# A change to a kernel

A Trainium2 kernel in Tile for eight cores. Each change is traced through the code before it is run; then its result is given, and at the end why.

## The inputs

From the reference program:

~~~python
kernel_name = 'mk_prb_d2_jaxref_r8_69645a'
~~~

The reference program's inputs, by name, type and shape, before any split over the cores:

~~~text
L0_attn_x: bfloat16 [4, 256, 512]
L0_attn_Wq: bfloat16 [512, 512]
L0_attn_Wk: bfloat16 [128, 512]
L0_attn_Wv: bfloat16 [128, 512]
L0_attn_Wo: bfloat16 [512, 512]
L0_ffn_W1: bfloat16 [512, 2048]
L0_ffn_fc1_bias: bfloat16 [2048]
L0_ffn_W2: bfloat16 [2048, 512]
L0_ffn_fc2_bias: bfloat16 [512]
L1_attn_w_qkv: bfloat16 [768, 512]
L1_attn_b_qkv: bfloat16 [768]
L1_attn_w_dense: bfloat16 [512, 512]
L1_attn_b_dense: bfloat16 [512]
L1_ffn_w12: bfloat16 [1024, 512]
L1_ffn_b12: bfloat16 [1024]
L1_ffn_w3: bfloat16 [512, 512]
L1_ffn_b3: bfloat16 [512]
~~~

## The kernel

This version passes the check below.

~~~python
import numpy as np
import ml_dtypes
import concourse.bass as bass
from concourse import mybir
BF = mybir.dt.bfloat16
F32 = mybir.dt.float32
I32 = mybir.dt.int32
ACTF = mybir.ActivationFunctionType
ALU = mybir.AluOpType
AX = mybir.AxisListType
GROUPS = [list(range(8))]
NEG = -1e30
Q2_MAX, K2_MAX = 1024.0, 81.0
Q1_MAX, K1_SUM_MAX = 16.0, 324.0
def input_shard_spec():
    all8 = ("core_a", "core_b", "hbm")
    return {
        "L0_attn_x": (("core_a", "core_b"), None, None),
        "L0_attn_Wo": (all8, None),
        "L0_ffn_W1": (None, "hbm"),
        "L0_ffn_fc1_bias": ("hbm",),
        "L0_ffn_W2": ("hbm", None),
        "L1_attn_w_qkv": (all8, None),
        "L1_attn_w_dense": (all8, None),
        "L1_ffn_w12": (all8, None),
        "L1_ffn_w3": (all8, None),
    }
def _tables():
    bf = ml_dtypes.bfloat16
    ident = np.eye(128, dtype=np.float32)
    i = np.arange(128)
    m = np.where(i[:, None] >= i[None, :], 0.0, NEG).astype(np.float32)
    consts = np.concatenate([ident, m, m.T], axis=1).astype(bf)
    inv = 1.0 / (1000000.0 ** (np.arange(0, 16, 2, dtype=np.float32) / 16))
    ang = np.outer(np.arange(256, dtype=np.float32), inv.astype(np.float32))
    emb = np.concatenate([ang, ang], axis=-1)
    sin = np.sin(emb)
    sin[:, 0:8] *= -1.0
    pen = np.where(np.arange(256) < 128, NEG, 0.0)[:, None]
    rope = np.concatenate([np.cos(emb), sin, pen, pen == 0], axis=1).astype(bf)
    return consts, rope
def kernel(tc, ins, outs):
    nc = tc.nc
    consts_np, rope_np = _tables()
    consts_d = nc.inline_tensor(consts_np, name="kconsts")
    rope_d = nc.inline_tensor(rope_np, name="krope")
    with (
        tc.sbuf_pool(name="sb", bufs=1) as sb,
        tc.sbuf_pool(name="wk", bufs=2) as wk,
        tc.psum_pool(name="big", bufs=2) as pbig,
        tc.psum_pool(name="sml", bufs=4) as psml,
        tc.manual_schedule(),
    ):
        _kernel(tc, nc, ins, outs, consts_d, rope_d, sb, wk, pbig, psml)
def _kernel(tc, nc, ins, outs, consts_d, rope_d, sb, wk, pbig, psml):
    V, A, G, PE = nc.vector, nc.scalar, nc.gpsimd, nc.tensor
    def PB(dt=F32, n=512):
        return pbig.tile([128, 2, n], dt, name="pb", tag="pb")
    def PS(dt=F32, n=512):
        return psml.tile([128, n], dt, name="ps", tag="ps")
    def PM(dt=BF, n=512):
        return PS(dt, n)
    def mm(out, lhsT, rhs, start, stop):
        return PE.matmul(out, lhsT=lhsT, rhs=rhs, start=start, stop=stop, skip_group_check=True)
    def T(name, shape, dt=BF):
        return sb.tile(shape, dt, name=name)
    A.preload_act_table_set("natural_log_exp_and_others")
    x_nat = T("x_nat", [128, 2, 512])
    consts = T("consts", [128, 128])
    wkv = T("wkv", [128, 2, 512])
    wq = T("wq", [128, 4, 512])
    x_d = ins["L0_attn_x"][:].rearrange("b t d -> (b t) d")
    nc.sync.dma_start(out=x_nat[:, 0, :], in_=x_d[0:128, :])
    nc.scalar.dma_start(out=x_nat[:, 1, :], in_=x_d[128:256, :])
    nc.sync.dma_start(out=consts[:], in_=consts_d[:, 0:128])
    wo = T("wo", [64, 512])
    nc.sync.dma_start(out=wo[:], in_=ins["L0_attn_Wo"][:, :])
    w1qkv = T("w1qkv", [96, 512])
    nc.scalar.dma_start(out=w1qkv[:], in_=ins["L1_attn_w_qkv"][:, :])
    nc.scalar.dma_start(out=wkv[:, 0, :], in_=ins["L0_attn_Wk"][:, :])
    nc.sync.dma_start(out=wkv[:, 1, :], in_=ins["L0_attn_Wv"][:, :])
    nc.scalar.dma_start(out=wq[:], in_=ins["L0_attn_Wq"][:, :].rearrange("(c p) d -> p c d", p=128))
    zero = T("zero", [128, 512])
    V.memset(zero[:], 0.0)
    eps = T("eps", [128, 1], F32)
    V.memset(eps[:], 1e-5)
    ones = T("ones", [128, 128])
    V.memset(ones[:], 1.0)
    W1 = T("W1", [128, 4, 1024])
    def load_w1(c):
        nc.sync.dma_start(
            out=W1[:, :, c * 512:(c + 1) * 512],
            in_=ins["L0_ffn_W1"][:, c * 512:(c + 1) * 512].rearrange("(k p) f -> p k f", p=128))
    brow = T("brow", [8, 2, 128])
    nc.sync.dma_start(out=brow[:, 0, :], in_=ins["L0_ffn_fc1_bias"][:].rearrange("(t p) -> t p", p=128))
    load_w1(0)
    load_w1(1)
    w12 = T("w12", [128, 512])
    nc.sync.dma_start(out=w12[:], in_=ins["L1_ffn_w12"][:, :])
    w3 = T("w3", [64, 512])
    nc.sync.dma_start(out=w3[:], in_=ins["L1_ffn_w3"][:, :])
    wd = T("wd", [64, 512])
    nc.sync.dma_start(out=wd[:], in_=ins["L1_attn_w_dense"][:, :])
    W2 = T("W2", [128, 8, 512])
    nc.sync.dma_start(out=W2[:], in_=ins["L0_ffn_W2"][:, :].rearrange("(k p) f -> p k f", p=128))
    nc.sync.dma_start(out=brow[:, 1, :], in_=ins["L1_ffn_b12"][:].rearrange("(t p) -> t p", p=128))
    brs = T("brs", [128, 768])
    e0 = T("e0", [128, 128])
    V.memset(e0[:], 0.0)
    V.memset(e0[0:1, :], 1.0)
    tris = T("tris", [128, 256])
    nc.sync.dma_start(out=tris[:], in_=consts_d[:, 128:384])
    pid = nc.partition_id()
    r = pid % 2
    peer = (pid // 2) * 2 + (1 - r)
    rope = T("rope", [128, 34])
    nc.sync.dma_start(out=rope[:], in_=rope_d[bass.ds(r * 128, 128), :])
    ident = consts[:, 0:128]
    tri = tris[:, 0:128]
    triT = tris[:, 128:256]
    def warm(n):
        pw = PM(F32, 256)
        for _ in range(2 * n):
            mm(pw[:], zero[:, 0:128], zero[:, 0:256], True, True)
    warm(5)
    qn = [T(f"qn{l}", [128, 2, 544]) for l in range(2)]
    kn = [T(f"kn{l}", [128, 2, 2, 4, 32]) for l in range(2)]
    vas = [T(f"va{l}", [128, 2, 8, 48]) for l in range(2)]
    oms = [T(f"om{l}", [128, 2, 48]) for l in range(2)]
    def permute(dst, src):
        G.tensor_copy(dst[:].rearrange("p (s a g e) -> p s a g e", s=2, a=2, g=4),
                      src[:].rearrange("p (s g a e) -> p s a g e", s=2, a=2, g=4))
    wop = T("wop", [64, 512])
    wdp = T("wdp", [64, 512])
    send1 = T("send1", [128, 640])
    every1 = T("every1", [128, 8, 640])
    send2 = T("send2", [128, 1024])
    every2 = T("every2", [128, 8, 1024])
    permute(wop, wo)
    def zeros(l):
        G.memset(kn[l][:], 0.0)
        G.memset(qn[l][:], 0.0)
        G.memset(vas[l][:], 0.0)
        G.memset(oms[l][:], 0.0)
        G.memset(oms[l][:, :, 16:32], 1.0)
    zeros(0)
    G.memset(brs[:], 0.0)
    zeros(1)
    G.tensor_copy(wdp[:].rearrange("p (a i g e) -> p a i g e", a=4, i=2, g=2),
                  wd[:].rearrange("p (a g i e) -> p a i g e", a=4, i=2, g=2))
    bb = T("bb", [128, 3, 512])
    for j, nm in enumerate(["L0_ffn_fc2_bias", "L1_attn_b_dense", "L1_ffn_b3"]):
        nc.sync.dma_start(out=bb[:, j, :], in_=ins[nm][:].unsqueeze(0).to_broadcast([128, 512]))
    nc.sync.dma_start(out=brs[0:1, :], in_=ins["L1_attn_b_qkv"][:].unsqueeze(0))
    def qslot(l, s):
        return qn[l][:, s, 0:512].rearrange("p (i g d) -> p i g d", i=4, g=4)
    def rsqrt_cols(var, out):
        lv = wk.tile([128, out.shape[1]], F32, name="lv")
        A.activation(lv[:], var, ACTF.Ln, bias=eps[:])
        A.activation(out, lv[:], ACTF.Exp, scale=-0.5)
    def allgather(dst, src):
        with tc.collective(replica_groups=GROUPS, shared_outs=[dst], sems=1) as cc:
            (recv,) = cc.sems
            inc = cc.remote_dma_broadcast_einops(dst, src, remote_sem=recv, repeat="R p f -> S p R f")
            cc.wait_inc(recv, inc, acquire=[dst])
    st = T("ln_st", [128, 2, 6], F32)
    mv = T("ln_mv", [128, 2, 2], F32)
    for t in range(2):
        V.bn_stats(st[:, t, :], x_nat[:, t, :])
    for t in range(2):
        V.bn_aggr(mv[:, t, :], st[:, t, :])
    rs = T("rs", [128, 2], F32)
    rsqrt_cols(mv[:, :, 1], rs[:])
    A.preload_act_table_set("gelu_apprx_tanh_and_others")
    xn = T("xn0", [128, 2, 512])
    for t in range(2):
        V.tensor_scalar(xn[:, t, :], x_nat[:, t, :], mv[:, t, 0:1], rs[:, t:t + 1], ALU.subtract, ALU.mult)
    wkvT = T("wkvT", [128, 4, 256])
    wqT = T("wqT", [128, 4, 512])
    pt = PB(BF, 640)
    for k in range(4):
        PE.transpose(pt[:, 0, k * 160 + 64:k * 160 + 160], w1qkv[:, k * 128:(k + 1) * 128], ident[0:96, 0:96])
    for k in range(4):
        PE.transpose(pt[:, 0, k * 160:k * 160 + 64], wop[:, k * 128:(k + 1) * 128], ident[0:64, 0:64])
    V.tensor_copy(send1[:], pt[:, 0, :])
    wkv_ps = [PM(), PM()]
    for j in range(2):
        for k in range(4):
            PE.transpose(wkv_ps[j][:, k * 128:(k + 1) * 128], wkv[:, j, k * 128:(k + 1) * 128], ident)
    V.tensor_copy(wkvT[:, :, 0:128], wkv_ps[0][:].rearrange("p (k o) -> p k o", k=4))
    A.copy(wkvT[:, :, 128:256], wkv_ps[1][:].rearrange("p (k o) -> p k o", k=4))
    def prep2():
        pt = PS(BF, 1024)
        for k in range(4):
            PE.transpose(pt[:, k * 128:(k + 1) * 128], w12[:, k * 128:(k + 1) * 128], ident)
        for k in range(4):
            PE.transpose(pt[:, 512 + k * 64:512 + (k + 1) * 64], w3[:, k * 128:(k + 1) * 128], ident[0:64, 0:64])
        for k in range(4):
            PE.transpose(pt[:, 768 + k * 64:768 + (k + 1) * 64], wdp[:, k * 128:(k + 1) * 128], ident[0:64, 0:64])
        V.tensor_copy(send2[:], pt[:])
    xnT = T("xnT", [128, 4, 2, 128])
    for t in range(2):
        pt = PM()
        for k in range(4):
            PE.transpose(pt[:, k * 128:(k + 1) * 128], xn[:, t, k * 128:(k + 1) * 128], ident)
        slot = r if t == 0 else 1 - r
        V.tensor_copy(xnT[:, :, bass.ds(slot, 1), :].rearrange("p k a t -> p k (a t)"),
                      pt[:].rearrange("p (k t) -> p k t", k=4))
    va0, va1 = vas
    nr = T("nr", [128, 48], F32)
    def norms(ps, j, sc):
        sq = T(f"sq{j}", [128, 16, 16], F32)
        A.activation(sq[:].rearrange("p h d -> p (h d)"), ps[:], ACTF.Square, scale=sc)
        sqs.append((sq, j))
    sqs = []
    def reduce_norms():
        sq, j = sqs.pop(0)
        V.tensor_reduce(nr[:, j * 16:(j + 1) * 16], sq[:], AX.X, ALU.add)
    def kproj0():
        pk = PM(F32, 256)
        for t in range(2):
            for k in range(4):
                mm(pk[:, t * 128:(t + 1) * 128], xnT[:, k, t, :], wkvT[:, k, 0:128], k == 0, k == 3)
        V.tensor_copy(kn[0][:, :, :, :, 0:16].rearrange("p t s g d -> p t (s g) d"),
                      pk[:].rearrange("p (t g d) -> p t g d", t=2, g=8))
        norms(pk, 2, (Q2_MAX / K2_MAX) ** 0.5)
    def vproj0():
        pv = PM(F32, 256)
        for t in range(2):
            for k in range(4):
                mm(pv[:, t * 128:(t + 1) * 128], xnT[:, k, t, :], wkvT[:, k, 128:256], k == 0, k == 3)
        V.tensor_copy(va0[:, :, :, 16:32], pv[:].rearrange("p (t g d) -> p t g d", t=2, g=8))
    def qproj0(s):
        pq = PM(F32, 256)
        for k in range(4):
            mm(pq[:], xnT[:, k, 0, :], wqT[:, k, s * 256:(s + 1) * 256], k == 0, k == 3)
        V.tensor_copy(qslot(0, s)[:, :, :, 0:16].rearrange("p i g d -> p g i d"),
                      pq[:].rearrange("p (g i d) -> p g i d", g=4, i=4))
        norms(pq, s, 1.0)
    qTt = [T(f"qT{l}", [128, 2, 4, 128]) for l in range(2)]
    def q_T(l, s, eng):
        pt = PM(BF)
        for i in range(4):
            PE.transpose(pt[:, i * 128:(i + 1) * 128], qn[l][:, s, i * 128:(i + 1) * 128], ident)
        eng(qTt[l][:, s], pt[:].rearrange("p (i t) -> p i t", i=4))
    def k_T(l, slots, dst, eng):
        pt = PM(BF, len(slots) * 256)
        for a, t in enumerate(slots):
            for s in range(2):
                c = (a * 2 + s) * 128
                PE.transpose(pt[:, c:c + 128], kn[l][:, t, s].rearrange("p g d -> p (g d)"), ident)
        eng(dst, pt[:].rearrange("p (a s t) -> p a s t", a=len(slots), s=2))
    kTs = [T(f"kT{l}", [128, 2, 2, 128]) for l in range(2)]
    kT0, kT1 = kTs
    bcf = T("bcf", [128, 8], F32)
    hT = T("hT", [128, 8, 256])
    def ffn_up(*tiles):
        for a in tiles:
            ps = PM(F32, 256)[:]
            for k in range(4):
                mm(ps, W1[:, k, a * 128:(a + 1) * 128], xnT[:, k, :, :].rearrange("p t c -> p (t c)"), k == 0, k == 3)
            A.activation(hT[:, a, :], ps, ACTF.Gelu_apprx_tanh, bias=bcf[:, a:a + 1])
    fsend = T("fsend", [128, 2])
    every_f = T("every_f", [128, 8, 2])
    safe = T("safe", [128, 1], F32)
    def check0():
        big = wk.tile([128, 1], F32, name="big")
        V.tensor_reduce(big[:], nr[:], AX.X, ALU.max)
        V.tensor_scalar(fsend[:, 0:1], big[:], Q2_MAX, None, ALU.is_gt)
    def all_safe(out, bad):
        ps = PM(F32, 8)
        mm(ps[:, 0:1], ones[:], bad, True, True)
        V.tensor_scalar(out, ps[:, 0:1], 0.5, None, ALU.is_lt)
    badk = T("badk", [128, 1])
    def check1():
        big = wk.tile([128, 1], F32, name="big1")
        V.tensor_reduce(big[:], qn[1][:].rearrange("p s (h d) -> p (s h) d", d=32)[:, :, 0:16], AX.XY, ALU.max,
                        apply_absolute_value=True)
        V.scalar_tensor_tensor(fsend[:, 1:2], big[:], Q1_MAX, badk[:], ALU.is_gt, ALU.add)
        allgather(every_f[:], fsend[:])
    def any_bad():
        ps = PM(F32, 16)
        mm(ps[0:1, 0:16], ones[:, 0:1], every_f[:].rearrange("p r c -> p (r c)"), True, True)
        tot = T("tot", [1, 1], F32)
        V.tensor_reduce(tot[:], ps[0:1, 0:16], AX.X, ALU.max)
        fl = T("fl", [1, 1], I32)
        V.tensor_scalar(fl[:], tot[:], 0.5, None, ALU.is_gt)
        return nc.values_load(fl[0:1, 0:1], min_val=0, max_val=1)
    def AV(l, n, last=False):
        s = n // 2
        if last:
            zz, oo = PM(F32, 128)[:], PM(F32, 128)[:]
        else:
            p = PM(F32, 256)
            zz, oo = p[:, 0:128], p[:, 128:256]
        for what, out in ((1, zz), (0, oo)):
            for kt in range(2):
                for par in range(2):
                    cols = slice(16 - 16 * par, 48 - 16 * par)
                    for c in range(4):
                        if l == 0:
                            g = c
                            P = PT0[s][:, n % 2, g, kt, par * 128:(par + 1) * 128]
                        else:
                            g, i = n % 2 * 2 + c % 2, c // 2 * 2 + par
                            P = PT1[:, kt, s, g, i * 128:(i + 1) * 128]
                        w = vas[l][:, kt, s * 4 + g, cols] if what == 0 else oms[l][:, kt, cols]
                        mm(out[c * 32:c * 32 + 32, :], w, P, kt + par == 0, kt + par == 2)
        rz = wk.tile([128, 128], F32, name="rz")
        V.reciprocal(rz[:], zz)
        V.tensor_tensor(ctxT[l][:, n, :], oo, rz[:], ALU.mult)
    def outproj(ps, l, every, ks):
        for k in ks:
            mm(ps[:], ctxT[l][:, k, :], every(k), l == 1 and k == 0, k == 3)
    ctxT = [T(f"ctxT{l}", [128, 4, 128]) for l in range(2)]
    PT0 = [T(f"PT0_{s}", [128, 2, 4, 2, 256]) for s in range(2)]
    PT1 = T("PT1", [128, 2, 2, 4, 512])
    qTs = [[qTt[l][:, s] for s in range(2)] for l in range(2)]
    scale = [0.25, 1.0 / 16]
    def probs0(n, gp):
        s, ip = n // 2, n % 2
        pb = PB()
        for kt in range(2):
            for gg in range(2):
                rows = slice(32 * (gp * 2 + gg), 32 * (gp * 2 + gg) + 32)
                mm(pb[:, gg, kt * 256:(kt + 1) * 256], kT0[rows, kt, s, :],
                   qTs[0][s][rows, ip * 2:ip * 2 + 2, :].rearrange("p i q -> p (i q)"), True, True)
        A.activation(PT0[s][:, ip, gp * 2:gp * 2 + 2, :, :].rearrange("p g k q -> p g (k q)"), pb[:], ACTF.Exp,
                     scale=scale[0])
    def own_mask():
        pb = PB()
        for b in range(2):
            mm(pb[:, b, :].rearrange("p (a k) -> p a k", a=4), ident,
               triT.unsqueeze(1).to_broadcast([128, 4, 128]), True, False)
        return pb
    def probs1(slot, s, gp, pb=None):
        if pb is None:
            pb = PB() if slot else own_mask()
        for ip in range(2):
            for gg in range(2):
                rows = slice(32 * (gp * 2 + gg), 32 * (gp * 2 + gg) + 32)
                mm(pb[:, gg, ip * 256:(ip + 1) * 256], kT1[rows, slot, s, :],
                   qTs[1][s][rows, ip * 2:ip * 2 + 2, :].rearrange("p i q -> p (i q)"), slot == 1, True)
        A.activation(PT1[:, slot, s, gp * 2:gp * 2 + 2, :], pb[:], ACTF.Exp, scale=scale[1])
    def true_max(l):
        for s in range(2):
            for g in range(4):
                rows = slice(32 * g, 32 * g + 32)
                pb = PB()
                for i in range(4):
                    for kt in range(2):
                        out = pb[:, i // 2, (i % 2) * 256 + kt * 128:(i % 2) * 256 + (kt + 1) * 128]
                        if l == 1:
                            mm(out, ident, tri if kt == 0 else rope[:, 32:33].to_broadcast([128, 128]), True, False)
                        mm(out, qTs[l][s][rows, i, :], kTs[l][rows, kt, s, :], l == 0, True)
                nm = wk.tile([128, 4], F32, name="nm")
                V.tensor_reduce(nm[:], pb[:].rearrange("p a (b k) -> p (a b) k", b=2), AX.X, ALU.max, negate=True)
                nms = wk.tile([128, 4], F32, name="nms")
                V.tensor_scalar(nms[:], nm[:], scale[l], None, ALU.mult)
                P = wk.tile([128, 4, 256], BF, name="P")
                for i in range(4):
                    A.activation(P[:, i, :], pb[:, i // 2, (i % 2) * 256:(i % 2) * 256 + 256], ACTF.Exp,
                                 bias=nms[:, i:i + 1], scale=scale[l])
                pt = PB(BF)
                for i in range(4):
                    for kt in range(2):
                        PE.transpose(pt[:, kt, i * 128:(i + 1) * 128], P[:, i, kt * 128:(kt + 1) * 128], ident)
                for kt in range(2):
                    if l == 1:
                        V.tensor_copy(PT1[:, kt, s, g, :], pt[:, kt, :])
                    else:
                        V.tensor_copy(PT0[s][:, :, g, kt, :], pt[:, kt, :].rearrange("p (a c) -> p a c", a=2))
            for ip in range(2):
                AV(l, s * 2 + ip)
    ysend = T("ysend", [128, 512])
    every_y = T("every_y", [128, 8, 512])
    def ffn_down(ps, col, a0, a1, stop=True):
        for a in range(a0, a1):
            mm(ps[:], hT[:, a, col:col + 128], W2[:, a, :], a == 0, a == 7 and stop)
    for kk in range(2):
        pt = PB(BF)
        for k2 in range(2):
            for c in range(4):
                k = kk * 2 + k2
                PE.transpose(pt[:, k2, c * 128:(c + 1) * 128], wq[:, c, k * 128:(k + 1) * 128], ident)
        (A.copy if kk == 0 else V.tensor_copy)(wqT[:, kk * 2:kk * 2 + 2, :], pt[:])
    ps = PM(BF, 8)
    PE.transpose(ps[:, 0:8], brow[0:8, 0, :], ident[0:8, 0:8])
    V.tensor_copy(bcf[:], ps[:, 0:8])
    kproj0()
    ffn_up(0)
    qproj0(0)
    qproj0(1)
    reduce_norms()
    reduce_norms()
    reduce_norms()
    check0()
    ffn_up(1, 2, 3, 4)
    all_safe(safe[:], fsend[:, 0:1])
    times_safe = lambda out, in_: V.tensor_scalar(out, in_, safe[:], None, ALU.mult)
    ffn_up(5, 6)
    q_T(0, 0, times_safe)
    k_T(0, (0, 1), kT0[:], V.tensor_copy)
    ffn_up(7)
    allgather(every1[:], send1[:])
    xb = T("xb", [128, 512], F32)
    G.tensor_tensor(xb[:], x_nat[:, bass.ds(r, 1), :].rearrange("p a f -> p (a f)"), bb[:, 0, :], ALU.add)
    b1 = T("b1", [128, 512], F32)
    G.tensor_tensor(b1[:], bb[:, 1, :], bb[:, 2, :], ALU.add)
    A.preload_act_table_set("natural_log_exp_and_others")
    probs0(0, 0)
    probs0(0, 1)
    q_T(0, 1, times_safe)
    py = PS()
    ffn_down(py, 128, 0, 5)
    probs0(1, 0)
    ffn_down(py, 128, 5, 8)
    V.tensor_copy(ysend[:], py[:])
    allgather(every_y[:], ysend[:])
    probs0(1, 1)
    vproj0()
    AV(0, 0)
    probs0(2, 0)
    prep2()
    allgather(every2[:], send2[:])
    probs0(2, 1)
    AV(0, 1)
    probs0(3, 0)
    py = PS()
    ffn_down(py, 0, 0, 1)
    probs0(3, 1)
    AV(0, 2)
    ffn_down(py, 0, 1, 3, False)
    woT = lambda k: every1[:, :, k * 160:k * 160 + 64]
    AV(0, 3, last=True)
    ffn_down(py, 0, 3, 8, False)
    outproj(py, 0, woT, (0, 1, 2, 3))
    xb2 = T("xb2", [128, 512], F32)
    G.tensor_tensor(xb2[:], xb[:], every_y[:, bass.ds(peer, 1), :].rearrange("p a f -> p (a f)"), ALU.add)
    x1 = T("x1", [128, 512], F32)
    st1 = T("ln_st1", [128, 6], F32)
    mv1 = T("ln_mv1", [128, 2], F32)
    rs1 = T("rs1", [128, 1], F32)
    xn1 = T("xn1", [128, 512])
    xn1T = T("xn1T", [128, 4, 128])
    qkv = T("qkv", [128, 2, 4, 6, 16])
    kvs = T("kvs", [128, 260])
    every_kv = T("every_kv", [128, 8, 260])
    safek = T("safek", [128, 2], F32)
    msk = T("msk", [128, 1], F32)
    G.tensor_copy(msk[:], rope[:, 33:34])
    V.tensor_scalar(oms[1][:, 1, 16:32], oms[1][:, 1, 16:32], msk[:], None, ALU.mult)
    b12 = T("b12", [128, 8])
    ps = PM(BF, 8)
    PE.transpose(ps[:, 0:8], brow[0:8, 1, :], ident[0:8, 0:8])
    V.tensor_copy(b12[:], ps[:, 0:8])
    u = T("u", [128, 512], F32)
    x4T = T("x4T", [128, 4, 128])
    x1p = T("x1p", [128, 512], F32)
    x1b = T("x1b", [128, 512], F32)
    y = T("y", [128, 512])
    ya = [T(f"ya{c}", [128, 8, 256]) for c in range(2)]
    e12 = every2[:, :, 0:512].rearrange("p s (k o) -> p s k o", k=4)
    wdT = lambda k: every2[:, :, 768 + k * 64:768 + (k + 1) * 64]
    out_v = outs[0][:].rearrange("b (h p) d -> p (b h) d", p=128)
    G.memset(kvs[:, 256:260], 0.0)
    clamp = lambda out, in_: V.tensor_scalar(out, in_, Q1_MAX, -Q1_MAX, ALU.min, ALU.max)
    def qkv_mm(out, s0, s1, c0, c1):
        bias = brs[:, s0 * 96:s1 * 96].rearrange("p (g o) -> p g o", o=96)[:, :, c0:c1]
        mm(out, e0[:], bias, True, False)
        for k in range(4):
            mm(out, xn1T[:, k, :], every1[:, s0:s1, k * 160 + 64 + c0:k * 160 + 64 + c1], False, k == 3)
    def rope_to(dst, src, shape, name):
        a, b = shape
        cos = rope[:, 0:16].unsqueeze(1).unsqueeze(1).to_broadcast([128, a, b, 16])
        t1 = wk.tile([128, a, b, 16], BF, name=name + "1")
        t2 = wk.tile([128, a, b, 16], BF, name=name + "2")
        V.tensor_tensor(t1[:], src, cos, ALU.mult)
        for hlf in range(2):
            sin = rope[:, 16 + hlf * 8:24 + hlf * 8].unsqueeze(1).unsqueeze(1).to_broadcast([128, a, b, 8])
            V.tensor_tensor(t2[:, :, :, hlf * 8:hlf * 8 + 8], src[:, :, :, 8 - hlf * 8:16 - hlf * 8], sin, ALU.mult)
        V.tensor_tensor(dst, t1[:], t2[:], ALU.add)
    def rope_q(s):
        rope_to(qslot(1, s)[:, :, :, 0:16].rearrange("p i g d -> p g i d"), qkv[:, s, :, 0:4, :], (4, 4), "rq")
    def ffn1_up(half):
        pg = PS()
        mm(pg[:].rearrange("p (a t) -> p a t", a=4), ident,
           b12[:, half * 4:half * 4 + 4].unsqueeze(2).to_broadcast([128, 4, 128]), True, False)
        for a in range(4):
            for k in range(4):
                mm(pg[:, a * 128:(a + 1) * 128], e12[:, half * 4 + a, k, :], xn1T[:, k, :], False, k == 3)
        return pg
    def layer1(py, fast):
        V.tensor_tensor(x1[:], py[:], xb2[:], ALU.add)
        G.tensor_tensor(x1p[:], x1[:], b1[:], ALU.add)
        if fast:
            masked = [own_mask(), own_mask()]
            warm(3)
        V.bn_stats(st1[:], x1[:])
        V.bn_aggr(mv1[:], st1[:])
        rsqrt_cols(mv1[:, 1:2], rs1[:])
        if fast:
            A.preload_act_table_set("exp_and_others")
        V.tensor_scalar(xn1[:], x1[:], mv1[:, 0:1], rs1[:], ALU.subtract, ALU.mult)
        pt = PM()
        for k in range(4):
            PE.transpose(pt[:, k * 128:(k + 1) * 128], xn1[:, k * 128:(k + 1) * 128], ident)
        V.tensor_copy(xn1T[:], pt[:].rearrange("p (k t) -> p k t", k=4))
        def q_mm(s):
            pq = PM(F32, 256)[:]
            qkv_mm(pq, 4 * s, 4 * s + 4, 0, 64)
            A.copy(qkv[:, s, :, 0:4, :].rearrange("p g a d -> p g (a d)"), pq.rearrange("p (g f) -> p g f", g=4))
        pk = PM(F32, 128)[:]
        qkv_mm(pk, 0, 8, 64, 80)
        A.copy(qkv[:, :, :, 4, :], pk.rearrange("p (s g d) -> p s g d", s=2, g=4))
        ks = wk.tile([128, 1], F32, name="ks")
        junk = wk.tile([128, 128], BF, name="junk")
        A.activation(junk[:], pk, ACTF.Square, accum_out=ks[:])
        q_mm(0)
        pv = PM(F32, 128)
        qkv_mm(pv[:], 0, 8, 80, 96)
        A.copy(kvs[:, 128:256], pv[:])
        rope_to(kvs[:, 0:128].rearrange("p (s g d) -> p s g d", s=2, g=4), qkv[:, :, :, 4, :], (2, 4), "rk")
        V.tensor_scalar(badk[:], ks[:], K1_SUM_MAX, None, ALU.is_gt)
        q_mm(1)
        rope_q(0)
        all_safe(kvs[:, 256:257], badk[:])
        allgather(every_kv[:], kvs[:])
        V.tensor_copy(kn[1][:, 0, :, :, 0:16], kvs[:, 0:128].rearrange("p (s g d) -> p s g d", s=2, g=4))
        G.tensor_copy(va1[:, 0, :, 16:32], kvs[:, 128:256].rearrange("p (g d) -> p g d", g=8))
        cp = clamp if fast else V.tensor_copy
        def cpk(slot):
            if not fast:
                return V.tensor_copy
            return lambda out, in_: V.tensor_scalar(out, in_, safek[:, slot:slot + 1], None, ALU.mult)
        V.tensor_copy(safek[:, 0:1], kvs[:, 256:257])
        q_T(1, 0, cp)
        k_T(1, (0,), kT1[:, 0:1], cpk(0))
        if fast:
            for n in range(2):
                probs1(0, 0, n, masked[n])
        rope_q(1)
        q_T(1, 1, cp)
        pg = [ffn1_up(0)]
        if fast:
            probs1(0, 1, 0)
        V.tensor_copy(kn[1][:, 1, :, :, 0:16],
                      every_kv[:, bass.ds(peer, 1), 0:128].rearrange("p c (s g d) -> p (c s) g d", s=2, g=4))
        V.tensor_copy(safek[:, 1:2], every_kv[:, bass.ds(peer, 1), 256:257].rearrange("p c f -> p (c f)"))
        G.tensor_scalar(va1[:, 1, :, 16:32],
                        every_kv[:, bass.ds(peer, 1), 128:256].rearrange("p c (g d) -> p (c g) d", g=8), msk[:], 1.0,
                        ALU.mult, ALU.mult)
        k_T(1, (1,), kT1[:, 1:2], cpk(1))
        if fast:
            probs1(0, 1, 1)
        A.activation(u[:], pg[0][:], ACTF.Tanh, scale=0.5)
        pg.append(ffn1_up(1))
        if fast:
            probs1(1, 0, 0)
            probs1(1, 0, 1)
            AV(1, 0)
            check1()
        V.scalar_tensor_tensor(u[:], u[:], 1.0, pg[0][:], ALU.add, ALU.mult)
        V.scalar_tensor_tensor(x4T[:].rearrange("p a t -> p (a t)"), u[:], 0.5, pg[1][:], ALU.mult, ALU.mult)
        if fast:
            probs1(1, 1, 0)
            AV(1, 1)
            probs1(1, 1, 1)
        pz = PS()
        for k in range(4):
            mm(pz[:], x4T[:, k, :], every2[:, :, 512 + k * 64:512 + (k + 1) * 64], k == 0, k == 3)
        V.tensor_tensor(x1b[:], pz[:], x1p[:], ALU.add)
        if fast:
            AV(1, 2)
            pz = PS()
            outproj(pz, 1, wdT, (0, 1))
            AV(1, 3, last=True)
            outproj(pz, 1, wdT, (2,))
            warm(1)
            outproj(pz, 1, wdT, (3,))
        else:
            true_max(1)
            pz = PS()
            outproj(pz, 1, wdT, range(4))
        with tc.collective(replica_groups=GROUPS, shared_outs=[ya[0][:], ya[1][:]], sems=2) as cc:
            for c in range(2):
                cs = slice(c * 256, (c + 1) * 256)
                V.tensor_tensor(y[:, cs], pz[:, cs], x1b[:, cs], ALU.add)
                inc = cc.remote_dma_broadcast_einops(ya[c][:], y[:, cs], remote_sem=cc.sems[c], repeat="R p f -> S p R f")
                cc.wait_inc(cc.sems[c], inc, acquire=[ya[c][:]])
        for c in range(2):
            (nc.sync if c == 0 else nc.scalar).dma_start(out=out_v[:, :, c * 256:(c + 1) * 256], in_=ya[c][:])
        return any_bad() if fast else None
    flag = layer1(py, True)
    with tc.If(flag != 0):
        for s in range(2):
            q_T(0, s, V.tensor_copy)
        true_max(0)
        py = PS()
        ffn_down(py, 0, 0, 8, False)
        outproj(py, 0, woT, range(4))
        layer1(py, False)
~~~

## The check

Each version is built for the chip and then run in the instruction-level simulator with its race detector on. The run must end, and the outputs must be finite and agree with the reference within bounds. A version can fail by a data race, a semaphore race, a deadlock, NaN or inf, wrong values, a read of memory that it has not written, or a refusal by the build. The simulator fills memory that was never written with NaN and refuses most reads of bytes that still belong to an earlier tile. Tile gives a tile its slot at its first write; tiles of one tag take their slots in the order in which the code first writes them, while other ready work may be reordered; a deadlock over slots is found when the kernel is built.

## Change 1, to the kernel above

~~~diff
--- before.py
+++ after.py
@@ -73,12 +73,12 @@
     nc.sync.dma_start(out=x_nat[:, 0, :], in_=x_d[0:128, :])
     nc.scalar.dma_start(out=x_nat[:, 1, :], in_=x_d[128:256, :])
     nc.sync.dma_start(out=consts[:], in_=consts_d[:, 0:128])
+    nc.scalar.dma_start(out=wkv[:, 0, :], in_=ins["L0_attn_Wk"][:, :])
+    nc.sync.dma_start(out=wkv[:, 1, :], in_=ins["L0_attn_Wv"][:, :])
     wo = T("wo", [64, 512])
     nc.sync.dma_start(out=wo[:], in_=ins["L0_attn_Wo"][:, :])
     w1qkv = T("w1qkv", [96, 512])
-    nc.scalar.dma_start(out=w1qkv[:], in_=ins["L1_attn_w_qkv"][:, :])
-    nc.scalar.dma_start(out=wkv[:, 0, :], in_=ins["L0_attn_Wk"][:, :])
-    nc.sync.dma_start(out=wkv[:, 1, :], in_=ins["L0_attn_Wv"][:, :])
+    nc.sync.dma_start(out=w1qkv[:], in_=ins["L1_attn_w_qkv"][:, :])
     nc.scalar.dma_start(out=wq[:], in_=ins["L0_attn_Wq"][:, :].rearrange("(c p) d -> p c d", p=128))
     zero = T("zero", [128, 512])
     V.memset(zero[:], 0.0)
@@ -122,7 +122,7 @@
         pw = PM(F32, 256)
         for _ in range(2 * n):
             mm(pw[:], zero[:, 0:128], zero[:, 0:256], True, True)
-    warm(5)
+    warm(8)
     qn = [T(f"qn{l}", [128, 2, 544]) for l in range(2)]
     kn = [T(f"kn{l}", [128, 2, 2, 4, 32]) for l in range(2)]
     vas = [T(f"va{l}", [128, 2, 8, 48]) for l in range(2)]
@@ -136,16 +136,15 @@
     every1 = T("every1", [128, 8, 640])
     send2 = T("send2", [128, 1024])
     every2 = T("every2", [128, 8, 1024])
-    permute(wop, wo)
-    def zeros(l):
+    for l in range(2):
         G.memset(kn[l][:], 0.0)
         G.memset(qn[l][:], 0.0)
         G.memset(vas[l][:], 0.0)
         G.memset(oms[l][:], 0.0)
         G.memset(oms[l][:, :, 16:32], 1.0)
-    zeros(0)
-    G.memset(brs[:], 0.0)
-    zeros(1)
+        if l == 0:
+            permute(wop, wo)
+            G.memset(brs[:], 0.0)
     G.tensor_copy(wdp[:].rearrange("p (a i g e) -> p a i g e", a=4, i=2, g=2),
                   wd[:].rearrange("p (a g i e) -> p a i g e", a=4, i=2, g=2))
     bb = T("bb", [128, 3, 512])
@@ -177,18 +176,19 @@
         V.tensor_scalar(xn[:, t, :], x_nat[:, t, :], mv[:, t, 0:1], rs[:, t:t + 1], ALU.subtract, ALU.mult)
     wkvT = T("wkvT", [128, 4, 256])
     wqT = T("wqT", [128, 4, 512])
-    pt = PB(BF, 640)
-    for k in range(4):
-        PE.transpose(pt[:, 0, k * 160 + 64:k * 160 + 160], w1qkv[:, k * 128:(k + 1) * 128], ident[0:96, 0:96])
-    for k in range(4):
-        PE.transpose(pt[:, 0, k * 160:k * 160 + 64], wop[:, k * 128:(k + 1) * 128], ident[0:64, 0:64])
-    V.tensor_copy(send1[:], pt[:, 0, :])
     wkv_ps = [PM(), PM()]
     for j in range(2):
         for k in range(4):
             PE.transpose(wkv_ps[j][:, k * 128:(k + 1) * 128], wkv[:, j, k * 128:(k + 1) * 128], ident)
     V.tensor_copy(wkvT[:, :, 0:128], wkv_ps[0][:].rearrange("p (k o) -> p k o", k=4))
     A.copy(wkvT[:, :, 128:256], wkv_ps[1][:].rearrange("p (k o) -> p k o", k=4))
+    def prep1():
+        pt = PS(BF, 640)
+        for k in range(4):
+            PE.transpose(pt[:, k * 160 + 64:k * 160 + 160], w1qkv[:, k * 128:(k + 1) * 128], ident[0:96, 0:96])
+        for k in range(4):
+            PE.transpose(pt[:, k * 160:k * 160 + 64], wop[:, k * 128:(k + 1) * 128], ident[0:64, 0:64])
+        V.tensor_copy(send1[:], pt[:])
     def prep2():
         pt = PS(BF, 1024)
         for k in range(4):
@@ -402,6 +402,7 @@
     q_T(0, 0, times_safe)
     k_T(0, (0, 1), kT0[:], V.tensor_copy)
     ffn_up(7)
+    prep1()
     allgather(every1[:], send1[:])
     xb = T("xb", [128, 512], F32)
     G.tensor_tensor(xb[:], x_nat[:, bass.ds(r, 1), :].rearrange("p a f -> p (a f)"), bb[:, 0, :], ALU.add)
@@ -482,11 +483,16 @@
         V.tensor_tensor(dst, t1[:], t2[:], ALU.add)
     def rope_q(s):
         rope_to(qslot(1, s)[:, :, :, 0:16].rearrange("p i g d -> p g i d"), qkv[:, s, :, 0:4, :], (4, 4), "rq")
-    def ffn1_up(half):
+    def ffn1_up(half, pg=None, second=False):
+        if second:
+            for a in range(2, 4):
+                for k in range(4):
+                    mm(pg[:, a * 128:(a + 1) * 128], e12[:, half * 4 + a, k, :], xn1T[:, k, :], False, k == 3)
+            return
         pg = PS()
         mm(pg[:].rearrange("p (a t) -> p a t", a=4), ident,
            b12[:, half * 4:half * 4 + 4].unsqueeze(2).to_broadcast([128, 4, 128]), True, False)
-        for a in range(4):
+        for a in range(2):
             for k in range(4):
                 mm(pg[:, a * 128:(a + 1) * 128], e12[:, half * 4 + a, k, :], xn1T[:, k, :], False, k == 3)
         return pg
@@ -520,49 +526,54 @@
         pv = PM(F32, 128)
         qkv_mm(pv[:], 0, 8, 80, 96)
         A.copy(kvs[:, 128:256], pv[:])
-        rope_to(kvs[:, 0:128].rearrange("p (s g d) -> p s g d", s=2, g=4), qkv[:, :, :, 4, :], (2, 4), "rk")
+        kown = kn[1][:, 0, :, :, 0:16]
+        rope_to(kown, qkv[:, :, :, 4, :], (2, 4), "rk")
+        A.copy(kvs[:, 0:128].rearrange("p (s g d) -> p s g d", s=2, g=4), kown)
         V.tensor_scalar(badk[:], ks[:], K1_SUM_MAX, None, ALU.is_gt)
+        rope_q(0)
+        all_safe(safek[:, 0:1], badk[:])
+        G.tensor_copy(kvs[:, 256:257], safek[:, 0:1])
+        allgather(every_kv[:], kvs[:])
         q_mm(1)
-        rope_q(0)
-        all_safe(kvs[:, 256:257], badk[:])
-        allgather(every_kv[:], kvs[:])
-        V.tensor_copy(kn[1][:, 0, :, :, 0:16], kvs[:, 0:128].rearrange("p (s g d) -> p s g d", s=2, g=4))
         G.tensor_copy(va1[:, 0, :, 16:32], kvs[:, 128:256].rearrange("p (g d) -> p g d", g=8))
         cp = clamp if fast else V.tensor_copy
         def cpk(slot):
             if not fast:
                 return V.tensor_copy
+            if slot == 0:
+                return lambda out, in_: A.activation(out, in_, ACTF.Copy, scale=safek[:, 0:1])
             return lambda out, in_: V.tensor_scalar(out, in_, safek[:, slot:slot + 1], None, ALU.mult)
-        V.tensor_copy(safek[:, 0:1], kvs[:, 256:257])
+        k_T(1, (0,), kT1[:, 0:1], cpk(0))
         q_T(1, 0, cp)
-        k_T(1, (0,), kT1[:, 0:1], cpk(0))
         if fast:
             for n in range(2):
                 probs1(0, 0, n, masked[n])
         rope_q(1)
+        pg = [ffn1_up(0)]
         q_T(1, 1, cp)
-        pg = [ffn1_up(0)]
-        if fast:
-            probs1(0, 1, 0)
+        V.tensor_copy(safek[:, 1:2], every_kv[:, bass.ds(peer, 1), 256:257].rearrange("p c f -> p (c f)"))
         V.tensor_copy(kn[1][:, 1, :, :, 0:16],
                       every_kv[:, bass.ds(peer, 1), 0:128].rearrange("p c (s g d) -> p (c s) g d", s=2, g=4))
-        V.tensor_copy(safek[:, 1:2], every_kv[:, bass.ds(peer, 1), 256:257].rearrange("p c f -> p (c f)"))
         G.tensor_scalar(va1[:, 1, :, 16:32],
                         every_kv[:, bass.ds(peer, 1), 128:256].rearrange("p c (g d) -> p (c g) d", g=8), msk[:], 1.0,
                         ALU.mult, ALU.mult)
+        if fast:
+            probs1(0, 1, 0)
+            ffn1_up(0, pg[0], True)
+            probs1(0, 1, 1)
+        else:
+            ffn1_up(0, pg[0], True)
         k_T(1, (1,), kT1[:, 1:2], cpk(1))
-        if fast:
-            probs1(0, 1, 1)
+        pg.append(ffn1_up(1))
         A.activation(u[:], pg[0][:], ACTF.Tanh, scale=0.5)
-        pg.append(ffn1_up(1))
         if fast:
             probs1(1, 0, 0)
-            probs1(1, 0, 1)
-            AV(1, 0)
-            check1()
+        ffn1_up(1, pg[1], True)
         V.scalar_tensor_tensor(u[:], u[:], 1.0, pg[0][:], ALU.add, ALU.mult)
         V.scalar_tensor_tensor(x4T[:].rearrange("p a t -> p (a t)"), u[:], 0.5, pg[1][:], ALU.mult, ALU.mult)
         if fast:
+            probs1(1, 0, 1)
+            AV(1, 0)
             probs1(1, 1, 0)
             AV(1, 1)
             probs1(1, 1, 1)
@@ -576,6 +587,7 @@
             outproj(pz, 1, wdT, (0, 1))
             AV(1, 3, last=True)
             outproj(pz, 1, wdT, (2,))
+            check1()
             warm(1)
             outproj(pz, 1, wdT, (3,))
         else:
~~~

### Trace

1. Hunks in order.
 a. Loads: `wkv` halves move ahead of `wo` and `w1qkv`; `w1qkv` moves to the sync queue. `warm(8)` replaces `warm(5)`, on one "ps" tile.
 b. `zeros(l)` becomes a loop; `permute(wop, wo)` and the `brs` memset sit inside it at `l == 0`.
 c. The `send1` transposes move from a "pb" tile into `prep1`, on `PS(BF, 640)`, called after `ffn_up(7)`.
 d. `ffn1_up` splits into blocks 0-1 and 2-3 of one PSUM tile.
 e. `layer1`: roped keys go to `kn[1]` first and are copied to `kvs` by A; `safek[:, 0:1]` is made first and copied to `kvs` by G; the gather moves before `q_mm(1)`; slot 0's key copy becomes a ScalarE activation; probs, halves and peer copies are reordered; `check1` moves after the second `outproj` call, the one for `(2,)`.

2. Loads. Are new destinations written before their readers? `wkv`, `wo` and `w1qkv` are each still written once, in program order ahead of the transposes. The Trainium skill's DMA page says DMAs on one queue do not finish in order, but each reader depends on its own tile's write, so Tile puts a wait on each. Sources and shapes are the same.

3. The loop. For l=0: memsets of `kn[0]`, `qn[0]`, `vas[0]`, `oms[0]`, then columns 16:32 of `oms[0]` to 1.0, then `permute(wop, wo)` and `G.memset(brs[:], 0.0)`. For l=1: the same memsets. `permute` is defined above the loop. Does `brs[0:1, :]` survive? Its DMA is still written after the loop, so the memset comes first. No remaining line calls `zeros`. The leftover name `l` is shadowed by a parameter wherever a helper uses `l`.

4. `prep1`. The tile is 640 × 2 = 1280 bytes, inside a 2048-byte bank. The columns for k=0 are 0..63 from `wop` and 64..159 from `w1qkv`; for k=3 they are 480..543 and 544..639. All 640 columns are written before `V.tensor_copy(send1[:], pt[:])`. Each run starts on a 4-byte boundary and has even length, so the pairwise transpose write is exact. The gather comes on the next line, and `every1` is first read in `outproj(py, 0, woT, ...)`, later. The "ps" tiles before it (`q_T`, `k_T`, `ffn_up(7)`) each have a prompt evacuation, so no slot is held in a cycle. The removed PB only shortens the "pb" sequence.

5. The split `ffn1_up`. Do the accumulation bits survive the gap? The first call writes all 512 fp32 columns with start True through `ident`, then adds blocks 0 and 1 with start False. The second call adds blocks 2 and 3 with start False. Only a start-True matmul or a transpose into the same bank would clear the bits, and the tile keeps its bank until its last reader. The matmuls between go to other tiles, hence other banks. `A.activation(u[:], pg[0][:], ACTF.Tanh...)` follows both halves of `pg[0]` in both branches; the last read of `pg[1]` follows `ffn1_up(1, pg[1], True)`, which is unconditional. All four blocks are present.

6. "ps" slots in the new `layer1`, four at a time: xn1T's pt, pk, pq0, pv; then the `all_safe` tile, pq1, the slot-0 k_T tile, the q_T(1,0) tile; then pg0, the q_T(1,1) tile, the slot-1 k_T tile, pg1; then AV(1,0), AV(1,1), pz. Does one wait on a later line?
 The `all_safe` tile needs the `xn1T` copy, earlier on V. pq1 needs `junk`, earlier on A. k_T needs A's copy of pq0, and q_T needs A's copy of pv. pg0 needs V's `safek[:, 0:1]` write.
 pg0 is released by the first `scalar_tensor_tensor`, which is now written before AV(1,0), with the tanh and both halves before that. AV(1,2) after pz needs pg1, released by the `x4T` line. No cycle over slots.

7. "pb" slots: masked[0], masked[1], then probs1(0,1,0), (0,1,1), (1,0,0), (1,0,1) and so on. Each reuse needs an Exp two tiles back. On A the order is the k_T activation, Exp(0,0,0), Exp(0,0,1), Exp(0,1,0), Exp(0,1,1), Tanh, Exp(1,0,0). Every PE producer is written before its consumer, and PE never waits for a later Exp.

8. Key path. `kown` has shape [128, 2, 4, 16], as does the `rope_to` output. V writes it after the memset of `kn[1]`; A copies it into `kvs[:, 0:128]`, which has 2·4·16 = 128 columns. `kvs[:, 128:256]` comes from pv, 256 from `G.tensor_copy(kvs[:, 256:257], safek[:, 0:1])`, and 257:260 from the earlier memset. All 260 columns are written before the gather. G reads SBUF only. Rounding is unchanged: bf16 once, then a bf16 copy.

9. Is the engine chain there acyclic? V's rk needs A's copy of pk; A's `kvs` copy needs V's rk; PE's `all_safe` matmul needs V's `badk`, which needs A's `ks`; A's copy of pq1 comes after. `rope_q(0)` needs only `q_mm(0)`, and `rope_q(1)` follows `q_mm(1)`. This closes.

10. The new operand: `A.activation(out, in_, ACTF.Copy, scale=safek[:, 0:1])`. The Trainium skill's ScalarE page allows scale as a per-partition [128,1] pointer and lists copy as filler in every table set. `safek` is F32, the input is bf16 PSUM (a legal read), and the output is bf16 SBUF `[128, 1, 2, 128]`, matching the view. Bias is left at its default, as in the Square call. `safek[:, 0:1]` is the all-core-partition flag, equal on every partition, so scaling transposed rows is the same product as before.

11. Peer side. `safek[:, 1:2]`, `kn[1][:, 1]` and `va1[:, 1]` all read `every_kv` after the gather's `acquire`; k_T for slot 1 follows both. probs1(0,1,·) needs `kT1[:, 0:1]` and q_T(1,1), both earlier. AV(1,0) reads `PT1[:, :, 0, 0:2, :]` for both kt, written by probs1(0,0,0) and probs1(1,0,0), both above it.

12. `check1`: `qn[1]` and `badk` are not rewritten between the old and new place; `every_f` is still read only in `any_bad`. The order of collectives is still every_f before `ya`, the same on all cores. The lines of `tc.collective` itself are not shown.

13. Slow path: `else: ffn1_up(0, pg[0], True)` completes pg0, and `cpk` returns a plain copy. `kvs` is rewritten by A and G after the first gather read it; those are tracked accesses, which Tile orders.

14. Weighing: no fault was met. The riskiest new access is the delayed accumulation into `pg` with start False, closed by the full-bank start-True bias matmul and the tile's exclusive bank. A smaller doubt is the builder's view of Copy with a pointer scale, which the ScalarE page supports. The forecast is a pass.

Verdict before the run: it passes the check (chance of passing: 88 in 100).

### Result

The version passed the check.

## Why change 1 passed

A near version read memory that it had not written, or went out of bounds:

~~~text
concourse.bass_interp.WorkerFailure: Worker process crashed during simulation: 1 (exit code 1), 2 (exit code 1), 3 (exit code 1), 4 (exit code 1), 5 (exit code 1), 6 (exit code 1), 7 (exit code 1), 8 (exit code 1)
Worker 1 raised RuntimeError: Attempt to read data for sbuf tensor qkv_668 (id: 83) accessed memory that's uninitialized
(The other workers' errors are in this exception's `raised`, and on stderr.)
~~~

From that version to this one:

~~~diff
--- before.py
+++ after.py
@@ -535,4 +535,5 @@
         G.tensor_copy(kvs[:, 256:257], safek[:, 0:1])
         allgather(every_kv[:], kvs[:])
+        q_mm(1)
         G.tensor_copy(va1[:, 0, :, 16:32], kvs[:, 128:256].rearrange("p (g d) -> p g d", g=8))
         cp = clamp if fast else V.tensor_copy
~~~

The change moves `q_mm(1)` from before `rope_q(0)` to after `allgather(every_kv[:], kvs[:])`. It is the only writer of one part of `qkv`: its `A.copy` fills `qkv[:, 1, :, 0:4, :]`. `q_mm(0)` fills `qkv[:, 0, :, 0:4, :]`, and the key copy fills `qkv[:, :, :, 4, :]` for both halves.

`rope_q(1)` reads `qkv[:, 1, :, 0:4, :]`. In this version `q_mm(1)` stands above it, so those bytes have a writer for the read to depend on. `rope_q(0)` and the key rope need nothing from it, so the later place is safe.

The near version differs by exactly the line `q_mm(1)`. Its run stopped with a read of uninitialized memory in `qkv_668`. The message names the tensor but not the reader; the only part of `qkv` that loses its writer is `qkv[:, 1, :, 0:4, :]`, and `rope_q(1)` alone reads it, so the reader is `rope_q(1)`. The rule, from the check's text and the message, is that every byte that a VectorE instruction such as this one reads must be written before the read.

The other changed risks also close. `ffn1_up(0, pg[0], True)` stands in both branches before the tanh, `ffn1_up(1, pg[1], True)` stands before the `x4T` line, and all 260 columns of `kvs` are written before the gather. The pass settles nothing about a chip, where this version was not run.

The trace in hindsight. The forecast was right. Step 9 holds the deciding fact, "`rope_q(1)` follows `q_mm(1)`", in one clause; it does not list which columns of `qkv` each copy writes. Step 14 ranks the split `pg` accumulation as the riskiest access, whereas the near run broke because the moved `q_mm(1)` was missing from it. The slot list in step 6 begins at the `xn1T` tile and so leaves out the `warm(3)` tile and `py` before it, and the tiles after `AV(1,2)`; the pass shows no deadlock there. The pass also settles step 14's doubt about Copy with a pointer scale, for the build and the simulator only. Step 12 notes that the lines of `tc.collective` are not shown, and step 13 relies on Tile ordering the rewrites of `kvs`.

To carry over. When a helper call that is the only writer of a slice is moved among other calls, list which columns each call writes and check that it still stands, once, before the first reader of that slice.
